# A change to a kernel

A Trainium2 kernel in Tile. Each change is traced through the code before it is run; then its result is given, and at the end why.

## The inputs

From the reference program:

~~~python
kernel_name = 'mk_seq_preln_d2_jaxref_r4_0e266a'
~~~

The reference program's inputs, by name, type and shape:

~~~text
L0_attn_x: float32 [1, 4096, 256]
L0_attn_Wk: float32 [64, 256]
L0_attn_Wv: float32 [64, 256]
L0_attn_Wq: float32 [64, 256]
L0_attn_fast_alpha: float32 []
L0_attn_slow_alpha: float32 []
L0_attn_nm_w1: float32 [128, 64]
L0_attn_nm_b1: float32 [128]
L0_attn_nm_w2: float32 [64, 128]
L0_attn_nm_b2: float32 [64]
L0_attn_ir_w1: float32 [64, 256]
L0_attn_ir_b1: float32 [64]
L0_attn_ir_w2: float32 [1, 64]
L0_attn_ir_b2: float32 [1]
L0_attn_pw: float32 [3, 256]
L0_attn_Wo: float32 [256, 64]
L0_attn_norm_w: float32 [64]
L0_ffn_w_router: float32 [256, 8]
L0_ffn_w1: float32 [8, 256, 1024]
L0_ffn_b1: float32 [8, 1024]
L0_ffn_w2: float32 [8, 1024, 256]
L0_ffn_b2: float32 [8, 256]
L1_attn_time_decay: float32 [256]
L1_attn_time_first: float32 [256]
L1_attn_W_tm: float32 [256, 768]
L1_attn_g1: float32 [256]
L1_attn_b1: float32 [256]
L1_attn_tmk: float32 [1, 1, 256]
L1_attn_tmv: float32 [1, 1, 256]
L1_attn_tmr: float32 [1, 1, 256]
L1_attn_W_cm: float32 [256, 1024]
L1_attn_W_cp: float32 [1024, 256]
L1_attn_g2: float32 [256]
L1_attn_b2: float32 [256]
L1_attn_cmk: float32 [1, 1, 256]
L1_attn_cmr: float32 [1, 1, 256]
L1_ffn_w1_w: float32 [1024, 256]
L1_ffn_w1_s: float32 [1024]
L1_ffn_w2_w: float32 [1024, 256]
L1_ffn_w2_s: float32 [1024]
L1_ffn_h1_w: float32 [1024, 1024]
L1_ffn_h1_s: float32 [1024]
L1_ffn_h2_w: float32 [1024, 1024]
L1_ffn_h2_s: float32 [1024]
L1_ffn_w3_w: float32 [256, 1024]
L1_ffn_w3_s: float32 [256]
~~~

## The kernel

This version passes the check below. Parts that the changes do not touch are left out, as marked.

~~~python
from contextlib import ExitStack
import concourse.bass as bass
import concourse.tile as tile
from concourse import mybir
from concourse.masks import make_identity
from concourse._compat import with_exitstack
F32 = mybir.dt.float32
I32 = mybir.dt.int32
F32R = mybir.dt.float32r
AF = mybir.ActivationFunctionType
ALU = mybir.AluOpType
AX = mybir.AxisListType
P = 128
S = 4096
D = 256
DS = 64
FF = 1024
NE = 8
TB = 512
NB = S // TB
NT = TB // P
PJ = 3 * DS + 3
SL = 256
NSLOT = 2 * S // SL + NE - 1
# ... lines 25 to 39 left out
def mk_seq_kernel(ctx: ExitStack, tc: tile.TileContext, a: dict, out: bass.AP):
    nc = tc.nc
    const = ctx.enter_context(tc.tile_pool(name="const", bufs=1))
    ps = ctx.enter_context(tc.tile_pool(name="ps", bufs=1, space=bass.MemoryType.PSUM))
    def psa(shape, name):
        return ps.tile(shape, F32, tag="a", name=name, bufs=3)
    def psb(shape, name):
        return ps.tile(shape, F32, tag="b", name=name, bufs=3)
    def psc(shape, name):
        return ps.tile(shape, F32, tag="c", name=name, bufs=1)
# ... lines 50 to 54 left out
    dram = ctx.enter_context(tc.tile_pool(name="dram", bufs=1, space=bass.MemoryType.DRAM))
    moe_c = ctx.enter_context(tc.tile_pool(name="moe_c", bufs=1))
    ctx_a = ExitStack()
    ac = ctx_a.enter_context(tc.tile_pool(name="ac", bufs=1))
    X = []
# ... lines 60 to 112 left out
    def bcast(ap, shape):
        return ap.to_broadcast(shape)
    class Plan:
        def __init__(self, steps=()):
            self.steps = list(steps)
        def at(self, time, rank, step):
            self.steps.append((time, rank, len(self.steps), step))
        def run(self):
            for _, _, _, step in sorted(self.steps, key=lambda s: s[:3]):
                step()
    MIX, OUT, FEED, REST = range(4)
# ... lines 124 to 138 left out
    def to_features(src, nt, evac, nm):
        for c in range(2):
            pt = psa([P, nt * P], f"{nm}_pt{c}")
# ... lines 142 to 148 left out
    xe_d = dram.tile([NE * S, D], F32, name="xe_d")
    ys_d = dram.tile([NE * S, D], F32, name="ys_d")
    NF = FF // P
    a1 = ctx_a.enter_context(tc.tile_pool(name="a1", bufs=1))
    a2 = ctx_a.enter_context(tc.tile_pool(name="a2", bufs=2))
# ... lines 154 to 164 left out
    with tc.tile_pool(name="pow", bufs=1) as tmp:
# ... lines 166 to 170 left out
        first = tmp.tile([P, P + 1], F32, name="first")
        nc.gpsimd.memset(first, 0.0)
        nc.gpsimd.memset(first[:, 0:1], 1.0)
        for f in range(2):
            half = slice(f * DS, (f + 1) * DS)
# ... lines 176 to 194 left out
    me = moe_stack.enter_context(tc.tile_pool(name="me", bufs=1, side="right"))
    before = ac.tile([P, NE, NE], F32, name="before")
# ... lines 197 to 218 left out
    run = ac.tile([P, NE], F32, name="run")
# ... lines 220 to 233 left out
    sid = ac.tile([P, NSLOT], F32, name="sid")
    nc.gpsimd.iota(
        sid, pattern=[[1, NSLOT]], base=0, channel_multiplier=0, allow_small_or_imprecise_dtypes=True
    )
    slots = ac.tile([P, NSLOT], F32, name="slots")
# ... lines 239 to 242 left out
    NFULL, FULL = 4, NB - 4
# ... lines 244 to 258 left out
        base=0, channel_multiplier=-1,
    )
    NS2 = SL // P
# ... lines 262 to 268 left out
    plan = Plan()
# ... lines 270 to 286 left out
    def flipped(z, c, nm):
        pt = z["pt"] = psb([P, TB], f"{nm}_pt{c}")
# ... lines 289 to 292 left out
    def project(b):
# ... lines 294 to 304 left out
        def flip(c):
            flipped(y, c, f"xnT_{b}")
        def keep(c):
# ... lines 308 to 339 left out
            y["ph"] = psb([P, TB], f"ph_{b}")
            nc.tensor.matmul(y["ph"], w_nm1, y["vh"], start=True, stop=True)
# ... lines 342 to 448 left out
    def factors(b, i):
# ... lines 450 to 452 left out
        def flip():
# ... lines 454 to 459 left out
        def keep():
# ... lines 461 to 481 left out
            y["pt"] = psb([P, 2, P], f"pt{j}_{t_}")
            for f in range(2):
                nc.tensor.transpose(y["pt"][:, f, :], y["L"][:, f, 0, :], ident)
# ... lines 485 to 574 left out
    def finish(b):
# ... lines 576 to 606 left out
        def neural():
            ns = z["ns"] = a2.tile([DS, TB], F32, tag="ns", name=f"ns_{b}")
            last = memory["ns"]
# ... lines 610 to 631 left out
            on = y["on"] = a1.tile([P, NT, DS], F32, tag="on", name=f"on_{b}")
# ... lines 633 to 640 left out
            nc.vector.tensor_reduce(rm, y["on"], AX.X, ALU.add)
# ... lines 642 to 662 left out
        def add_out(g):
            nc.vector.tensor_tensor(
                X[b][:, 2 * g : 2 * g + 2, :], X[b][:, 2 * g : 2 * g + 2, :], y["px"], ALU.add
            )
        for t, rank, fn in (
            (56, REST, errors), (56.5, REST, offsets), (57, REST, squares), (57.5, REST, scaled),
            (59.5, REST, surprise), (61.5, REST, spread), (60.5, REST, reads), (61.5, REST, reads2),
            (63, MIX, flip_u), (63.5, REST, updates),
            (65, REST, neural), (68, MIX, flip_n), (68.5, REST, add_neural), (70, REST, squares_o),
            (71, REST, roots_o), (73, REST, norm_o), (75, MIX, flip_o), (75.5, REST, keep_o),
            (77, MIX, lambda: out_(0)), (77.5, REST, lambda: add_out(0)),
            (78, MIX, lambda: out_(1)), (78.5, REST, lambda: add_out(1)),
        ):
            plan.at(4 * PACE * b + t, rank, fn)
    def route(b):
        y = {}
        bs = slice(b * NT, (b + 1) * NT)
        sh = [P, NT, NE, NE]
        def mom(i):
            moments(b, y, "ln1", i)
            if i == 3:
                nc.sync.dma_start(
                    out=x1_d[b * TB : (b + 1) * TB, :].rearrange("(i p) d -> p i d", p=P), in_=X[b]
# ... lines 686 to 693 left out
        def flip(c):
            flipped(y, c, f"xr_{b}")
        def keep(c):
            if c == 0:
                y["xT"] = a1.tile([P, 2, TB], F32, tag="xnT", name=f"xrT_{b}")
            nc.scalar.copy(y["xT"][:, c, :], y["pt"])
        def logits():
            y["pl"] = psb([P, NT, NE], f"pl_{b}")
            for i in range(NT):
                for c in range(2):
                    nc.tensor.matmul(
                        y["pl"][:, i, :], y["xT"][:, c, i * P : (i + 1) * P], w_rt[:, c, :],
                        start=(c == 0), stop=(c == 1),
                    )
        def below():
            mx = a2.tile([P, NT], F32, tag="mx", name=f"rmx_{b}")
            nc.vector.tensor_reduce(mx, y["pl"], AX.X, ALU.max)
            y["pr"] = a2.tile([P, NT, NE], F32, tag="rp", name=f"rp_{b}")
            nc.vector.tensor_tensor(
                y["pr"], y["pl"], bcast(mx.unsqueeze(2), [P, NT, NE]), ALU.subtract
# ... lines 714 to 716 left out
        def probs():
            pr = y["pr"]
            sm = a2.tile([P, NT], F32, tag="sm", name=f"rs_{b}")
            nc.vector.tensor_reduce(sm, pr, AX.X, ALU.add)
            nc.vector.reciprocal(sm, sm)
            nc.vector.tensor_tensor(pr, pr, bcast(sm.unsqueeze(2), [P, NT, NE]), ALU.mult)
            y["pj"], y["pi"] = bcast(pr.unsqueeze(2), sh), bcast(pr.unsqueeze(3), sh)
        def equal():
            y["eq"] = a1.tile(sh, F32, tag="eq", name=f"eq_{b}")
            nc.vector.tensor_tensor(y["eq"], y["pj"], y["pi"], ALU.is_equal)
            nc.vector.tensor_tensor(y["eq"], y["eq"], bcast(before.unsqueeze(1), sh), ALU.mult)
        def ranks():
            gt = a1.tile(sh, F32, tag="gt", name=f"gt_{b}")
            nc.vector.tensor_tensor(gt, y["pj"], y["pi"], ALU.is_gt)
            nc.vector.tensor_tensor(gt, gt, y["eq"], ALU.add)
            y["rk"] = a2.tile([P, NT, NE], F32, tag="rk", name=f"rk_{b}")
            nc.vector.tensor_reduce(y["rk"], gt, AX.X, ALU.add)
        def chosen():
            y["mask"] = a2.tile([P, NT, NE], F32, tag="mask", name=f"mask_{b}")
            nc.vector.tensor_scalar(y["mask"], y["rk"], 1.5, None, ALU.is_lt)
            for q in range(2):
                nc.vector.tensor_scalar(sel[:, q, bs, :], y["rk"], float(q), None, ALU.is_equal)
# ... lines 739 to 745 left out
        def places():
            pc = y["pc"]
            pos = a2.tile([P, NT, NE], F32, tag="pos", name=f"pos_{b}")
            for i in range(NT):
                nc.vector.tensor_tensor(pos[:, i, :], pc[:, 0, i, :], run, ALU.add)
                nc.vector.tensor_tensor(run, pc[:, 1, i, :], run, ALU.add)
            sp = a2.tile([P, 2, NT, NE], F32, tag="sp", name=f"sp_{b}")
            nc.vector.tensor_tensor(
                sp, sel[:, :, bs, :], bcast(pos.unsqueeze(1), [P, 2, NT, NE]), ALU.mult
            )
            nc.vector.tensor_reduce(place[:, :, bs], sp, AX.X, ALU.add)
            nc.vector.tensor_copy(placei[:, :, bs], place[:, :, bs])
        def firsts():
            y["sc"] = a2.tile([P, 2, NT], F32, tag="sc", name=f"sc_{b}")
            nc.vector.tensor_scalar(y["sc"], place[:, :, bs], 1.0 / SL, None, ALU.mult)
            si = a2.tile([P, 2, NT], I32, tag="si", name=f"si_{b}")
# ... lines 762 to 773 left out
            after = a2.tile([P, 2 * NT], F32, tag="after", name=f"after_{b}")
# ... lines 775 to 782 left out
        def entries():
            sn = [P, NSLOT, 2 * NT]
            y["en"] = a1.tile(sn, F32, tag="en", name=f"en_{b}")
            nc.vector.tensor_tensor(
                y["en"], bcast(y["nr"].unsqueeze(1), sn), bcast(sid.unsqueeze(2), sn), ALU.is_equal
            )
            nc.vector.tensor_tensor(
                y["en"], y["en"],
                bcast(y["sf"].rearrange("p q i -> p (q i)").unsqueeze(1), sn), ALU.mult,
            )
        def table():
            es = a2.tile([P, NSLOT], F32, tag="es", name=f"es_{b}")
            nc.vector.tensor_reduce(es, y["en"], AX.X, ALU.add)
            nc.vector.tensor_tensor(slots, slots, es, ALU.add)
        def sends(q):
            for i in range(NT):
                t = b * NT + i
                send(
                    nc.gpsimd.indirect_dma_start(
                        out=xe_d,
                        out_offset=bass.IndirectOffsetOnAxis(ap=placei[:, q, t : t + 1], axis=0),
# ... lines 804 to 806 left out
        def gates():
            sg = a2.tile([P, 2, NT, NE], F32, tag="sp", name=f"sg_{b}")
            nc.vector.tensor_tensor(
                sg, sel[:, :, bs, :], bcast(y["pr"].unsqueeze(1), [P, 2, NT, NE]), ALU.mult
            )
            nc.vector.tensor_reduce(gate[:, :, bs], sg, AX.X, ALU.add)
        for t, rank, fn in (
            *((i / 2, REST, lambda i=i: mom(i)) for i in range(NT)), (1.5, REST, roots),
            *((3.5 + i / 2, REST, lambda i=i: norm(i)) for i in range(NT)),
            (6, MIX, lambda: flip(0)), (6.5, REST, lambda: keep(0)),
            (7, MIX, lambda: flip(1)), (7.5, REST, lambda: keep(1)),
            (9, MIX, logits), (9.5, REST, below), (12, REST, exps), (14, REST, probs),
            (15, REST, equal), (16, REST, ranks), (17, REST, chosen), (19, MIX, counts),
            (19.5, REST, places), (20.5, REST, lambda: sends(0)), (21.5, REST, lambda: sends(1)),
            (20.5, REST, firsts), (22, MIX, count_firsts), (22.5, REST, numbers), (23.5, REST, entries),
# ... lines 822 to 824 left out
    def full_slots():
        y = {}
        def pick():
            sh, n = [P, NFULL, NE * NFULL], NE * NFULL
            full = a1.tile([P, NE, NFULL], F32, tag="full", name="full")
            nc.vector.tensor_tensor(full, bcast(run.unsqueeze(2), [P, NE, NFULL]), offs, ALU.subtract)
            nc.vector.tensor_scalar(full, full, float(SL), None, ALU.is_ge)
            full = full.rearrange("p e j -> p (e j)")
            rank = a1.tile([P, n], F32, tag="frank", name="frank")
            nc.vector.tensor_tensor_scan(rank, ones[:, :n], full, 0.0, ALU.mult, ALU.add)
            nc.vector.tensor_tensor(rank, rank, full, ALU.mult)
            at = a1.tile(sh, F32, tag="fat", name="fat")
            nc.vector.tensor_tensor(
                at, bcast(rank.unsqueeze(1), sh), bcast(sid[:, 1 : NFULL + 1].unsqueeze(2), sh),
                ALU.is_equal,
            )
            nc.vector.tensor_tensor(
                at, at, bcast(offs.rearrange("p e j -> p (e j)").unsqueeze(1), sh), ALU.mult
            )
            y["off"] = a1.tile([P, NFULL], F32, tag="foff", name="foff")
            nc.vector.tensor_reduce(y["off"], at, AX.X, ALU.add)
            nc.vector.tensor_copy(offk, y["off"][0:1, :])
            ge = a1.tile([1, NFULL, NE], F32, tag="fge", name="fge")
            nc.vector.tensor_tensor(
                ge, bcast(y["off"][0:1].unsqueeze(2), [1, NFULL, NE]),
                bcast(ebase[0:1].unsqueeze(1), [1, NFULL, NE]), ALU.is_ge,
            )
            es = a1.tile([1, NFULL], F32, tag="fes", name="fes")
            nc.vector.tensor_reduce(es, ge, AX.X, ALU.add)
            nc.vector.tensor_scalar(expk, es, -1.0, None, ALU.add)
        def turn():
            y["pB"] = psb([NSLOT, 1], "pfB")
            nc.tensor.matmul(y["pB"], slots, ones[:, 0:1], start=True, stop=True)
        def marks():
            y["B"] = a1.tile([NSLOT, 1], F32, tag="fB", name="fB")
            nc.vector.tensor_copy(y["B"], y["pB"])
            eq = a1.tile([NSLOT, NFULL], F32, tag="feq", name="feq")
            nc.vector.tensor_scalar(eq, y["off"][:NSLOT, :], y["B"], None, ALU.is_equal)
            y["m"] = a1.tile([NSLOT, 1], F32, tag="fm", name="fm")
            nc.vector.tensor_reduce(y["m"], eq, AX.X, ALU.add)
# ... lines 865 to 867 left out
        def without():
            nr = a1.tile([NSLOT, 1], F32, tag="fnr", name="fnr")
            nc.vector.scalar_tensor_tensor(nr, y["m"], float(2 * NSLOT), y["pc"], ALU.mult, ALU.add)
            nc.vector.tensor_tensor(nr, own_sid[:NSLOT], nr, ALU.subtract)
            nc.vector.tensor_scalar(slots, slots, 0.0, None, ALU.mult)
            nc.vector.tensor_scalar(
                slots[:NSLOT, :], sid[:NSLOT, :], nr, y["B"], ALU.is_equal, ALU.mult
            )
            n = a1.tile([P, 1], F32, tag="fn", name="fn")
            nc.vector.tensor_scalar(n, started["n"], -float(NFULL), None, ALU.add)
            started["n"] = n
        for t, rank, fn in (
            (25.2, REST, pick), (25.3, MIX, turn), (26, REST, marks), (26.5, MIX, before_),
# ... lines 881 to 883 left out
    def gelu(out, x, bias):
        nc.scalar.activation(out, x, AF.Gelu_apprx_tanh, bias=bias)
    def full_slot(k, ups, downs):
        z = {}
        def tokens():
            z["e"] = nc.values_load(expk[0:1, k : k + 1], engines=[on.SP], min_val=0, max_val=NE - 1)
            z["row"] = nc.values_load(
                offk[0:1, k : k + 1], engines=[on.SP], min_val=0, max_val=NE * S - SL
            )
            if k < 2:
                if k == 0:
                    early["xg"] = a1.tile([P, NT, D], F32, tag="xn", name="xg_f")
                z["xg"] = early["xg"][:, NS2 * k : NS2 * (k + 1), :]
            else:
                z["xg"] = a1.tile([P, NS2, D], F32, tag=("vh", "hn")[k - 2], name=f"xg_f{k}")
            nc.sync.dma_start(
                out=z["xg"], in_=xe_d[bass.ds(z["row"], SL), :].rearrange("(i p) d -> p i d", p=P)
            )
        def fetch():
            z["w1"] = a2.tile([P, 2, FF], F32, tag="LY0", name=f"w1_f{k}")
            nc.sync.dma_start(
                out=z["w1"], in_=a["w1"][bass.ds(z["e"], 1)].rearrange("e (c p) h -> p (e c) h", p=P)
            )
            z["b1"] = me.tile([P, NF], F32, tag="b1", name=f"b1_f{k}", bufs=2)
            nc.sync.dma_start(out=z["b1"], in_=a["vecs"][:, bass.ds(z["e"] * NF + OB1, NF)])
            z["b2"] = me.tile([P, D], F32, tag="b2", name=f"b2_f{k}", bufs=2)
            nc.sync.dma_start(
                out=z["b2"], in_=a["b2"][bass.ds(z["e"], 1), :].to_broadcast([P, D])
            )
        def fetch2():
            z["w2"] = a2.tile([P, NF, D], F32, tag="LY0", name=f"w2_f{k}")
            nc.sync.dma_start(
                out=z["w2"],
                in_=a["w2"][bass.ds(z["e"], 1)].rearrange("e (c p) n -> p (e c) n", p=P),
            )
        def flip():
            z["pt"] = psa([P, 2, SL], f"pxg_f{k}")
            for c in range(2):
                for i in range(NS2):
                    nc.tensor.transpose(
                        z["pt"][:, c, i * P : (i + 1) * P], z["xg"][:, i, c * P : (c + 1) * P], ident
                    )
        def keep():
            z["xT"] = me.tile([P, 2, SL], F32, tag="xT", name=f"xgT_f{k}")
            nc.vector.tensor_copy(z["xT"], z["pt"])
        def up(h):
            z["ph", h] = psa([P, SL], f"peh_f{k}_{h}")
            for c in range(2):
                nc.tensor.matmul(
                    z["ph", h], z["w1"][:, c, h * P : (h + 1) * P], z["xT"][:, c, :],
                    start=(c == 0), stop=(c == 1),
                )
        def keep_up(h):
            if h == 0:
                z["hT"] = me.tile([P, NF, SL], F32, tag="hT", name=f"hT_f{k}")
            gelu(z["hT"][:, h, :], z["ph", h], z["b1"][:, h : h + 1])
        def down(i, q):
            if q == 0:
                z["px"] = psa([P, D], f"peo_f{k}_{i}")
            for h in (2 * q, 2 * q + 1):
                nc.tensor.matmul(
                    z["px"], z["hT"][:, h, i * P : (i + 1) * P], z["w2"][:, h, :],
                    start=(h == 0), stop=(h == NF - 1),
                )
        def add(i):
            if i == 0:
                z["y"] = me.tile([P, NS2, D], F32, tag="y", name=f"y_f{k}", bufs=2)
            nc.vector.tensor_tensor(z["y"][:, i, :], z["px"], z["b2"], ALU.add)
        def store():
            nc.sync.dma_start(
                out=ys_d[bass.ds(z["row"], SL), :].rearrange("(i p) d -> p i d", p=P), in_=z["y"]
            )
        plan.at(FULL_AT, REST, tokens)
        if k == 0:
            plan.at(FULL_AT + 0.1, REST, fetch)
            plan.at(FULL_AT + 0.2, REST, fetch2)
        plan.at(ups[0] - 2, MIX, flip)
        plan.at(ups[0] - 1.5, OUT, keep)
        du, dd = (ups[1] - ups[0]) / NF, (downs[1] - downs[0]) / NF
        for h in range(NF):
            plan.at(ups[0] + du * h, FEED, lambda h=h: up(h))
            plan.at(ups[0] + du * (h + 1), OUT, lambda h=h: keep_up(h))
        for i in range(NS2):
            for q in range(NF // 2):
                plan.at(downs[0] + dd * (4 * i + q), FEED, lambda i=i, q=q: down(i, q))
            plan.at(downs[0] + dd * (4 * i + 4), OUT, lambda i=i: add(i))
        plan.at(downs[1] + 0.1, REST, store)
        return fetch, fetch2
# ... lines 972 to 978 stand in the diff
        off = a1.tile([1, NREST], F32, tag="toff", name="off")
        nc.vector.tensor_copy(off, po)
        nc.vector.tensor_copy(t["off"], off)
        sn = [1, NREST, NE]
        ge = a1.tile(sn, F32, tag="tge", name="ge")
        nc.vector.tensor_tensor(
            ge, bcast(off.unsqueeze(2), sn), bcast(ebase[0:1].unsqueeze(1), sn), ALU.is_ge
        )
# ... lines 987 to 997 stand in the diff
    at = (
        ((END - 25, END - 17), (END - 17, END - 5)), ((END - 5, END + 3), (END + 3, END + 12.5)),
        ((END + 13, END + 21), (END + 21, END + 29)), ((END + 29, END + 37), (END + 37, END + 45)),
    )
    plan.at(END + 25.5, REST, table_end)
    loads = [full_slot(k, *at[k]) for k in range(NFULL)]
    for k in range(1, NFULL):
        plan.at(at[k - 1][0][1] + 0.1, REST, loads[k][0])
        plan.at(at[k - 1][1][1] + 0.2, REST, loads[k][1])
    for b in range(NB):
        project(b)
        for i in range(NT):
            factors(b, i)
        finish(b)
        route(b)
    with tc.manual_schedule(engines={on.PE, on.Activation, on.DVE, on.SP}):
        plan.run()
    expi, offi, counti = early["exp"], early["off"], early["n"]
# ... lines 1016 to 1018 left out
    mw = moe_stack.enter_context(tc.tile_pool(name="mw", bufs=2, side="right", reuse_waits="tile"))
    mt = moe_stack.enter_context(tc.tile_pool(name="mt", bufs=2, side="right", reuse_waits="tile"))
# ... lines 1021 to 1025 left out
    flag = moe_c.tile([P, 1], F32, name="flag")
    flagi = moe_c.tile([1, 1], I32, name="flagi")
    FFP = [(nm, src, j, CH // n, n) for nm, src, k, n in FFW for j in range(0, k, CH // n)]
    odd = mt.tile([P, len(FFP)], F32, name="odd", bufs=1)
    def ff_check(plan, time, q):
# ... lines 1031 to 1037 left out
        def differences():
# ... lines 1039 to 1041 left out
            nc.vector.tensor_reduce(
                odd[:, q : q + 1], z["t"].rearrange("p c n -> p (c n)"), AX.X, ALU.max
            )
        for k, step in ((0, load), (11, differences)):
            plan.at(time + k, REST, step)
    def ff_flag():
        nc.vector.tensor_reduce(flag, odd, AX.X, ALU.max)
        pfl = psc([1, P], "pfl")
        nc.tensor.transpose(pfl, flag, ident)
        nc.vector.tensor_reduce(flag[0:1, :], pfl, AX.X, ALU.max)
        nc.vector.tensor_copy(flagi, flag[0:1, :])
    w_tm = rw.tile([P, 2, 3 * D], F32, name="w_tm")
    w_cm = rw.tile([P, 2, FF], F32, name="w_cm")
# ... lines 1055 to 1081 stand in the diff
                    out=z["w1"], in_=a["w1"][bass.ds(e, 1)].rearrange("e (c p) h -> p (e c) h", p=P)
                )
                z["b1"] = mw.tile([P, NF], F32, tag="b1", name=f"b1_{s}", bufs=3)
                nc.sync.dma_start(out=z["b1"], in_=a["vecs"][:, bass.ds(e * NF + OB1, NF)])
                z["e"] = e
                z["b2"] = mw.tile([P, D], F32, tag="b2", name=f"b2_{s}", bufs=3)
                nc.sync.dma_start(out=z["b2"], in_=a["b2"][bass.ds(e, 1), :].to_broadcast([P, D]))
            def fetch2():
                z["w2"] = mw.tile([P, NF, D], F32, tag="w2", name=f"w2_{s}")
                nc.sync.dma_start(
                    out=z["w2"],
                    in_=a["w2"][bass.ds(z["e"], 1)].rearrange("e (c p) n -> p (e c) n", p=P),
                )
# ... lines 1095 to 1119 stand in the diff
                for h in (2 * k, 2 * k + 1):
                    nc.tensor.matmul(
                        z["px"], z["hT"][:, h, i * P : (i + 1) * P], z["w2"][:, h, :],
                        start=(h == 0), stop=(h == NF - 1),
                    )
            def add(i):
                if i == 0:
                    z["y"] = mt.tile([P, NS2, D], F32, tag="y", name=f"y_{s}")
# ... lines 1128 to 1154 stand in the diff
                lambda w=w, nm=nm: nc.sync.dma_start(
                    out=w, in_=a[nm].rearrange("(c p) n -> p c n", p=P)
                ),
            )
        for q in range(len(FFP)):
            ff_check(plan, 12 * q, q)
        plan.at(12 * len(FFP) + 4, REST, ff_flag)
        return plan
    def other_slots(s):
# ... lines 1164 to 1170 stand in the diff
    NI = TC // P
    mhalf = moe_c.tile([P, 2, NI], F32, name="mhalf")
    nc.gpsimd.memset(mhalf, -0.5)
    def root_of(rs, var):
        nc.vector.tensor_scalar(rs, var, LN_EPS, None, ALU.add)
        nc.gpsimd.tensor_tensor(rs, rs, mhalf[:, 0, :], ALU.pow)
    def half_tanh(x):
        nc.scalar.activation(x, x, AF.Tanh, scale=0.5)
    def tokens(d, n):
        return d[n * TC : (n + 1) * TC, :].rearrange("(i p) d -> p i d", p=P)
    TURN = 22
    WHEN = dict(
        load=2, gathers=(-2, -1, 0, 1), combine=12, moments=13, roots=13, norm_a=14, norm_i=14,
# ... lines 1184 to 1189 left out
        up=(57, 58, 60, 61), share_r=60, gate_r=61, down=(66, 67, 68, 69), gated_c=69, total_c=71,
        flip_out=73, result_c=74, done=75,
    )
    def mixing(own, plan):
# ... lines 1194 to 1196 left out
        at = plan.at
# ... lines 1198 to 1223 left out
        def flipped(src, nm):
            pt = psb([P, 2, TC], nm)
            for c in range(2):
                for i in range(NI):
                    nc.tensor.transpose(
                        pt[:, c, i * P : (i + 1) * P], src[:, i, c * P : (c + 1) * P], ident
                    )
            return pt
        def fetch(n):
# ... lines 1233 to 1239 left out
            def gather(q, i):
# ... lines 1241 to 1243 left out
                nc.gpsimd.indirect_dma_start(
                    out=z["yg"][:, q, i, :], out_offset=None, in_=ys_d,
                    in_offset=bass.IndirectOffsetOnAxis(ap=placei[:, q, t : t + 1], axis=0),
# ... lines 1247 to 1252 left out
        def time_mix(n):
# ... lines 1254 to 1288 left out
            def keep_i():
                xiT = z["xiT"] = c2.tile([P, 2, TC], F32, tag="fT", name=f"xiT_{n}")
                for c in range(2):
                    nc.scalar.activation(
                        xiT[:, c, :], z["pi"][:, c, :], AF.Identity, scale=col("g1", c),
                        bias=col("b1", c),
# ... lines 1295 to 1318 left out
            for rank, step in (
                (REST, combine), (REST, moments), (REST, roots), (REST, norm_a), (MIX, flip_a),
                (REST, keep_a), (REST, norm_i), (MIX, flip_i), (REST, keep_i),
            ):
                at(base + WHEN[step.__name__], rank, step)
            for j in range(3):
                at(base + WHEN["project"][j], MIX, lambda j=j: project(j))
                at(base + WHEN["share"][j], REST, lambda j=j: share(j))
                at(base + WHEN["mix"][j], REST, lambda j=j: mix(j))
        def wkv(n):
# ... lines 1329 to 1337 left out
            def keep(nm, y):
                nc.vector.tensor_copy(carry[nm], y[:, :, -1:])
            def maxima():
                m = with_last("wm", "m")
                for h in range(2):
                    nc.vector.tensor_tensor_scan(
                        m[:, h, 1:], bcast(col("wd", h), [P, TC]), z["kvr", 0][:, h, :],
                        carry["m"][:, h, :], ALU.add, ALU.max,
                    )
                keep("m", m)
# ... lines 1348 to 1360 left out
            def sums():
# ... lines 1362 to 1367 left out
                keep("s", s_)
            def logs():
                nc.scalar.activation(z["eb"], z["s"], AF.Ln, bias=eps8)
            def differences():
                bb = with_last("wa", "bb")
                nc.vector.tensor_tensor(bb[:, :, 1:], z["m"][:, :, 1:], z["eb"], ALU.add)
                keep("bb", bb)
# ... lines 1375 to 1402 left out
            def state():
# ... lines 1404 to 1409 left out
                keep("aa", aa)
# ... lines 1411 to 1431 left out
            for rank, step in (
                (REST, maxima), (REST, steps), (REST, decays), (REST, sums), (MIX, logs),
                (REST, differences), (REST, sides), (REST, weights), (REST, gates), (REST, values),
                (REST, state), (REST, total), (REST, divide), (REST, gated), (REST, result),
            ):
                at(base + WHEN[step.__name__], rank, step)
            for q in range(4):
                at(base + WHEN["invert"][q], REST, lambda q=q: invert(q))
        def channel_mix(n, turn):
# ... lines 1441 to 1461 left out
            def flip():
                z["pc"] = flipped(z["xn"], f"xcT_{n}")
            def keep():
# ... lines 1465 to 1479 left out
            def up(g, h):
                pk = z["pk", g, h] = psb([P, 2, TC], f"pcm_{n}_{g}_{h}")
                for u in range(2):
                    j = 4 * g + 2 * u + h
                    for c in range(2):
                        nc.tensor.matmul(
                            pk[:, u, :], w_cm[:, c, j * P : (j + 1) * P], z["xnT"][:, c, :],
                            start=(c == 0), stop=(c == 1),
                        )
            def mix(g, h):
                nc.vector.scalar_tensor_tensor(
                    z["k2"][:, g, h], z["pk", g, h], col("cmk", h),
                    bcast(z["xk"][:, h : h + 1, :], [P, 2, TC]), ALU.mult, ALU.add,
# ... lines 1493 to 1505 left out
            def down(c, half):
                if c == 0 and half == 0:
                    z["pv"] = psc([P, 2, TC], f"pcp_{n}")
                for q in range(NF // 2):
                    g, h, u = half, q // 2, q % 2
                    j = 4 * g + 2 * u + h
                    nc.tensor.matmul(
                        z["pv"][:, c, :], w_cp[:, j, c * P : (c + 1) * P], z["k2"][:, g, h, u, :],
                        start=(half == 0 and q == 0), stop=(half == 1 and q == NF // 2 - 1),
# ... lines 1515 to 1523 left out
                z["py"] = psb([P, NI, D], f"py_{n}")
# ... lines 1525 to 1532 left out
            for rank, name, step in (
                (MIX, "flip_back", flip_back), (REST, "moments_c", moments), (REST, "roots_c", roots),
                (REST, "norm_c", norm), (MIX, "flip_c", flip), (REST, "keep_c", keep),
                (REST, "shares", shares), (REST, "share_r", share_r), (OUT, "gate_r", gate_r),
                (REST, "gated_c", gated), (REST, "total_c", total), (MIX, "flip_out", flip_out),
                (REST, "result_c", result),
            ):
                at(base + WHEN[name], rank, step)
            for (g, h), t in zip(((0, 0), (0, 1), (1, 0), (1, 1)), WHEN["up"]):
                at(base + t, MIX, lambda g=g, h=h: up(g, h))
                for q, step in ((1, mix), (2, relu), (2, square)):
                    at(base + t + q, REST, lambda step=step, g=g, h=h: step(g, h))
            for (c, half), t in zip(((0, 0), (0, 1), (1, 0), (1, 1)), WHEN["down"]):
                at(base + t, MIX, lambda c=c, half=half: down(c, half))
        chunks = []
        for n in range(NC):
            fetch(n)
# ... lines 1550 to 1554 left out
    def ff_norm(cf, at, n, x, time):
# ... lines 1556 to 1572 left out
        for t, step in ((1, moments), (1, roots), (2, norm)):
            at(time + t, REST, step)
        return lambda: z["xn"]
    def ff_split(own, plan):
        d2 = own.enter_context(tc.tile_pool(name="d2", bufs=2, reuse_waits="tile"))
        at = plan.at
        TP = 2 * TC
# ... lines 1580 to 1585 left out
        def halves(tag, shape, nm, bufs=None):
# ... lines 1587 to 1594 left out
        def pair(p, two, base):
            z = {"part": {}}
            def flip(g):
                z["pt"] = psf([P, 2, TC], f"xfT_{two[g][0]}")
                for c in range(2):
                    for i in range(NI):
                        nc.tensor.transpose(
                            z["pt"][:, c, i * P : (i + 1) * P],
                            two[g][1]()[:, i, c * P : (c + 1) * P], ident,
                        )
            def keep(g):
# ... lines 1606 to 1608 left out
                nc.scalar.copy(hi, z["pt"])
                nc.vector.tensor_tensor(lo, z["pt"], hi.bitcast(F32), ALU.subtract)
            def fetch(q):
                w = d2.tile([P, FF], F32R, tag="part", name=f"part_{p}_{q}", bufs=4)
                if q < 4:
                    v = w.rearrange("p (i c n) -> p i c n", i=2, c=2)
                    cut = slice(2 * q * P, 2 * (q + 1) * P)
# ... lines 1616 to 1628 left out
            def first(j):
# ... lines 1630 to 1636 left out
            def layer(l, src, j, half):
                nm = ("sh1", "sh2")[l]
                if half == 0:
                    z[nm, j] = psf([P, TP], f"p{nm}_{p}_{j}")
                for k in range(half * NF // 2, (half + 1) * NF // 2):
                    product(z[nm, j], z["part"][4 + NF * l + j][:, k, :], z[src], k, NF)
            def last(i, ks):
# ... lines 1644 to 1656 left out
            def act(nm, j):
# ... lines 1658 to 1660 left out
                if nm == "h0":
                    sl = d2.tile([P, TP], F32, tag="sl", name=f"sl_{p}_{j}")
                    nc.scalar.activation(sl, z["h0", j, 0], AF.Silu, scale=col("s1", j))
                    nc.vector.scalar_tensor_tensor(
                        h, z["h0", j, 1], col("s2", j), sl, ALU.mult, ALU.mult
# ... lines 1666 to 1677 left out
            def scale(i):
# ... lines 1679 to 1682 left out
                else:
                    nc.vector.tensor_tensor(
                        z["ot", 1], z["two"], bcast(cols("s3").unsqueeze(1), [P, NI, D]), ALU.mult
                    )
            def store(g):
                nc.vector.tensor_tensor(z["ot", g], z["ot", g], z["xo", g], ALU.add)
                nc.sync.dma_start(out=tokens(out, two[g][0]), in_=z["ot", g])
            for g in range(2):
                for rank, step in ((MIX, flip), (REST, keep)):
                    at(max(two[g][2] + 4.5, CUT), rank, lambda step=step, g=g: step(g))
                for t, rank, step in ((44, REST, again), (49, REST, store)):
                    at(base + t + 2 * g, rank, lambda step=step, g=g: step(g))
            for j in range(NF):
                at(base + 6 + j, FEED, lambda j=j: first(j))
                at(base + 7 + j, OUT, lambda j=j: act("h0", j))
                at(base + 7 + j + (1.2 if j < NF - 1 else 0.1), OUT, lambda j=j: split("h0", j))
            for l, src in ((0, "h0"), (1, "sh1")):
                t = base + 14 + 2 * NF * l
                for j in range(NF):
                    for half in range(2):
                        at(
                            t + 2 * j + half, FEED,
                            lambda l=l, src=src, j=j, half=half: layer(l, src, j, half),
                        )
                    at(t + 2 * j + 2, OUT, lambda l=l, j=j: act(("sh1", "sh2")[l], j))
                    at(t + 2 * j + (2.1 if j < NF - 1 else 2), OUT, lambda l=l, j=j: split(("sh1", "sh2")[l], j))
            at(base + 46, FEED, lambda: last(0, range(NF - 2)))
            at(base + 46.5, FEED, lambda: last(1, range(NF - 2)))
            at(base + 47, FEED, lambda: last(0, range(NF - 2, NF)))
            at(base + 47, FEED, lambda: last(1, range(NF - 2, NF)))
            for i in range(2, 2 * NI):
                at(base + 46 + i, FEED, lambda i=i: last(i, range(NF)))
            for i in range(3):
                at(base + (50 if i == 2 else 48), OUT, lambda i=i: scale(i))
            for q in range(4 + 2 * NF + 2):
                at(base + 2 * q + (1.6 if q == 2 else 0.3), MIX, lambda q=q: fetch(q))
        return pair
    def ff_whole(own):
        d1 = own.enter_context(tc.tile_pool(name="d1", bufs=1))
        d2 = own.enter_context(tc.tile_pool(name="d2", bufs=2))
# ... lines 1723 to 1729 left out
        for b in range(NB):
# ... lines 1731 to 1737 left out
            to_features(xn, NT, lambda c, pt: nc.vector.tensor_copy(xnT[:, c, :], pt), f"xgT_{b}")
            cur = d2.tile([P, NF, TB], F32, tag="h", name=f"g0_{b}")
            for j in range(NF):
# ... lines 1741 to 1746 left out
                sl = d2.tile([P, TB], F32, tag="sl", name=f"gl_{b}_{j}")
                nc.scalar.activation(sl, p1, AF.Silu, scale=col("s1", j))
                nc.vector.scalar_tensor_tensor(cur[:, j, :], p2, col("s2", j), sl, ALU.mult, ALU.mult)
# ... lines 1750 to 1769 left out
                nc.gpsimd.tensor_tensor(ot[:, i, :], ot[:, i, :], xb[:, i, :], ALU.add)
            nc.sync.dma_start(
                out=out[b * TB : (b + 1) * TB, :].rearrange("(i p) d -> p i d", p=P), in_=ot
            )
    front = Plan()
    chunks = mixing(ctx_r, front)
    chunks = chunks[1:] + chunks[:1]
    cf = ctx_r.enter_context(tc.tile_pool(name="cf", bufs=1))
    chunks = [(n, x, time, ff_norm(cf, front.at, n, x, time)) for n, x, time in chunks]
    front.steps.sort(key=lambda s: s[:3])
    later = [s for s in front.steps if s[0] >= CUT]
    both = first_slots()
    for t, rank, _, step in front.steps[: len(front.steps) - len(later)]:
# ... lines 1783 to 1790 stand in the diff
        pair = ff_split(own, plan)
        for n, x, time, _ in chunks:
            plan.at(time, REST, lambda n=n, x=x: nc.sync.dma_start(out=tokens(x2_d, n), in_=x()))
        for p in range(NC // 2):
            two = [(n, xn, time) for n, _, time, xn in chunks[2 * p : 2 * p + 2]]
            pair(p, two, two[1][2])
        with tc.manual_schedule():
            plan.run()
    ctx_r.close()
    inexact = nc.values_load(flagi, min_val=0, max_val=1)
    with tc.If(inexact > 0):
        with ExitStack() as own:
            ff_whole(own)
def kernel(**inputs):
# ... lines 1805 to 1814 left out
    def spread(v):
        return _np.broadcast_to(v.reshape(1, -1), (P, v.size))
    A0, M0, A1, M1 = "L0_attn_", "L0_ffn_", "L1_attn_", "L1_ffn_"
    parts = {
# ... lines 1819 to 1824 left out
        "b1e": chunks(g[M0 + "b1"]),
# ... lines 1826 to 1828 left out
        "b1": chunks(g[A1 + "b1"]),
# ... lines 1830 to 1841 left out
    lay = {
        "x": g[A0 + "x"].reshape(S, D),
# ... lines 1844 to 1854 left out
        "w1": g[M0 + "w1"],
# ... lines 1856 to 1874 left out
    out = nc.dram_tensor("out_dram", (S, D), F32, kind="ExternalOutput").ap()
# ... lines 1876 to 1878 left out
    return _np.asarray(r.results[0]["out_dram"]).reshape(1, S, D)
~~~

## The check

Each version is built for the chip and then run in the instruction-level simulator with its race detector on. The run must end, and the outputs must be finite and agree with the reference within bounds. A version can fail by a data race, a semaphore race, a deadlock, NaN or inf, wrong values, a read of memory that it has not written, or a refusal by the build. The simulator fills memory that was never written with NaN and refuses most reads of bytes that still belong to an earlier tile. Tile gives a tile its slot at its first write; tiles of one tag take their slots in the order in which the code first writes them, while other ready work may be reordered; a deadlock over slots is found when the kernel is built.

## Change 1, to the kernel above

~~~diff
--- before.py
+++ after.py
@@ -972,7 +972,7 @@
     def table_end():
         t = dict(
             exp=moe_c.tile([1, NREST], I32, name="expi"), off=moe_c.tile([1, NREST], I32, name="offi"),
-            n=moe_c.tile([1, 1], I32, name="counti"),
+            n=moe_c.tile([1, 1], I32, name="counti"), late=moe_c.tile([1, 1], I32, name="latei"),
         )
         po = psb([1, NREST], "po_t")
         nc.tensor.matmul(po, ones[:, 0:1], slots[:, :NREST], start=True, stop=True)
@@ -987,11 +987,31 @@
         es = a1.tile([1, NREST], F32, tag="tes", name="es")
         nc.vector.tensor_reduce(es, ge, AX.X, ALU.add)
         nc.vector.tensor_scalar(t["exp"], es, -1.0, None, ALU.add)
-        nc.vector.tensor_copy(t["n"], started["n"][0:1, :])
+        n = started["n"][0:1, :]
+        nc.vector.tensor_copy(t["n"], n)
+        sh, few = [1, NHALF, NE], slice(NSURE - NHALF, NSURE)
+        mid = a1.tile([1, NHALF], F32, tag="tmid", name="mid")
+        nc.vector.tensor_scalar(mid, off[:, few], float(P), None, ALU.add)
+        over = a1.tile(sh, F32, tag="tover", name="over")
+        nc.vector.tensor_tensor(
+            over, bcast(run[0:1].unsqueeze(1), sh), bcast(mid.unsqueeze(2), sh), ALU.is_gt
+        )
+        nc.vector.tensor_tensor(over, over, ge[:, few, :], ALU.mult)
+        most = a1.tile([1, NHALF + 1], F32, tag="tmost", name="most")
+        nc.vector.tensor_reduce(most[:, :NHALF], over, AX.X, ALU.max)
+        nc.vector.tensor_tensor(
+            mid, sid[0:1, few], bcast(n, [1, NHALF]), ALU.is_lt
+        )
+        nc.vector.tensor_tensor(most[:, :NHALF], most[:, :NHALF], mid, ALU.mult)
+        nc.vector.tensor_scalar(most[:, NHALF:], n, float(NSURE), None, ALU.is_gt)
+        late = a1.tile([1, 1], F32, tag="tlate", name="late")
+        nc.vector.tensor_reduce(late, most, AX.X, ALU.max)
+        nc.vector.tensor_copy(t["late"], late)
         early.update(t)
     on = mybir.EngineType
     early = {}
     NREST = NSLOT - NFULL
+    NSURE, NHALF = 2 * S // SL + 3 - NFULL, 3
     FULL_AT = 4 * PACE * FULL + ROUTE + 28
     END = 4 * PACE * (NB - 1) + LAST
     full_slots()
@@ -1055,27 +1075,30 @@
     w_cp = rw.tile([P, NF, D], F32, name="w_cp")
     SLOT = 2 * NF
     CUT = 121.5
-    NSURE = 2 * S // SL + 3 - NFULL
     AMONG = ((0, 0.0), (6, 8.3), (7, 9.5), (8, 12.5), (12, 24.5), (22, 3.0 * SLOT))
     def among(t):
         turn, t = t // TURN, t % TURN
         for (t0, at0), (t1, at1) in zip(AMONG, AMONG[1:]):
             if t0 <= t < t1:
                 return 13 * SLOT + 3 * SLOT * turn + at0 + (at1 - at0) * (t - t0) / (t1 - t0)
-    def experts(slots, last):
+    def experts(slots, half, first=0):
         plan = Plan()
-        s0 = slots[0]
+        s0, last = slots[0], slots[-1]
+        def start(s):
+            return SLOT * (min(s, half) - s0) + NF * max(s - half, 0)
         def slot(s):
             z = {}
+            n = 1 if s >= half else NS2
+            sl = n * P
             def fetch():
                 e = nc.values_load(expi[0:1, s : s + 1], engines=[on.SP], min_val=0, max_val=NE - 1)
                 z["row"] = nc.values_load(
                     offi[0:1, s : s + 1], engines=[on.Pool], min_val=0, max_val=NE * S - SL
-                )
+                ) + first
                 z["xg"] = mt.tile([P, NS2, D], F32, tag="xg", name=f"xg_{s}", bufs=3)
                 nc.gpsimd.dma_start(
-                    out=z["xg"],
-                    in_=xe_d[bass.ds(z["row"], SL), :].rearrange("(i p) d -> p i d", p=P),
+                    out=z["xg"][:, :n, :],
+                    in_=xe_d[bass.ds(z["row"], sl), :].rearrange("(i p) d -> p i d", p=P),
                 )
                 z["w1"] = mw.tile([P, 2, FF], F32, tag="w1", name=f"w1_{s}")
                 nc.sync.dma_start(
@@ -1095,25 +1118,25 @@
             def flip():
                 z["pt"] = psa([P, 2, SL], f"pxg_{s}")
                 for c in range(2):
-                    for i in range(NS2):
+                    for i in range(n):
                         nc.tensor.transpose(
                             z["pt"][:, c, i * P : (i + 1) * P], z["xg"][:, i, c * P : (c + 1) * P],
                             ident,
                         )
             def keep():
                 z["xT"] = mt.tile([P, 2, SL], F32, tag="xT", name=f"xgT_{s}")
-                nc.vector.tensor_copy(z["xT"], z["pt"])
+                nc.vector.tensor_copy(z["xT"][:, :, :sl], z["pt"][:, :, :sl])
             def up(h):
                 z["ph", h] = psa([P, SL], f"peh_{s}_{h}")
                 for c in range(2):
                     nc.tensor.matmul(
-                        z["ph", h], z["w1"][:, c, h * P : (h + 1) * P], z["xT"][:, c, :],
+                        z["ph", h][:, :sl], z["w1"][:, c, h * P : (h + 1) * P], z["xT"][:, c, :sl],
                         start=(c == 0), stop=(c == 1),
                     )
             def keep_up(h):
                 if h == 0:
                     z["hT"] = mt.tile([P, NF, SL], F32, tag="hT", name=f"hT_{s}")
-                gelu(z["hT"][:, h, :], z["ph", h], z["b1"][:, h : h + 1])
+                gelu(z["hT"][:, h, :sl], z["ph", h][:, :sl], z["b1"][:, h : h + 1])
             def down(i, k):
                 if k == 0:
                     z["px"] = psa([P, D], f"peo_{s}_{i}")
@@ -1128,27 +1151,29 @@
                 nc.vector.tensor_tensor(z["y"][:, i, :], z["px"], z["b2"], ALU.add)
             def store():
                 nc.gpsimd.dma_start(
-                    out=ys_d[bass.ds(z["row"], SL), :].rearrange("(i p) d -> p i d", p=P), in_=z["y"]
-                )
-            base = SLOT * (s - s0)
+                    out=ys_d[bass.ds(z["row"], sl), :].rearrange("(i p) d -> p i d", p=P),
+                    in_=z["y"][:, :n, :],
+                )
+            base = start(s)
             plan.at(base - SLOT - NF + 0.5 if s > s0 + 1 else s - s0 - 20, REST, fetch)
             plan.at(base - 0.1 if s > s0 + 1 else s - s0 - 20, REST, fetch2)
             plan.at(base - NF + 0.5, MIX, flip)
             plan.at(base - NF + 1, OUT, keep)
+            step = n / NS2
             for h in range(NF):
-                plan.at(base + h, FEED, lambda h=h: up(h))
-                plan.at(base + h + 1, OUT, lambda h=h: keep_up(h))
-            base += SLOT + (NF if s < last else 0)
-            for i in range(NS2):
+                plan.at(base + h * step, FEED, lambda h=h: up(h))
+                plan.at(base + (h + 1) * step, OUT, lambda h=h: keep_up(h))
+            base = start(s + 1) + (step * NF if s + 1 >= half else NF) if s < last else base + NF * step
+            for i in range(n):
                 for k in range(NF // 2):
                     plan.at(base + 4 * i + k, FEED, lambda i=i, k=k: down(i, k))
                 plan.at(base + 4 * i + 4, OUT, lambda i=i: add(i))
-            plan.at(base + NF, REST, store)
+            plan.at(base + 4 * n, REST, store)
         for s in slots:
             slot(s)
         return plan
     def first_slots():
-        plan = experts(range(NSURE), NSURE - 1)
+        plan = experts(range(NSURE), NSURE - NHALF)
         for k, (w, nm) in enumerate(((w_tm, "W_tm"), (w_cm, "W_cm"), (w_cp, "W_cp"))):
             plan.at(
                 40 + 20 * k, REST,
@@ -1164,7 +1189,7 @@
         if s < NREST:
             with tc.If(n_slots > s):
                 with tc.manual_schedule():
-                    experts([s], s).run()
+                    experts([s], NREST).run()
                 other_slots(s + 1)
     TC = 256
     NC = S // TC
@@ -1783,8 +1808,13 @@
         both.at(among(t), rank, step)
     with tc.manual_schedule():
         both.run()
-    n_slots = nc.values_load(counti, min_val=0, max_val=NREST)
-    other_slots(NSURE)
+    late = nc.values_load(early["late"], min_val=0, max_val=1)
+    with tc.If(late > 0):
+        few = range(NSURE - NHALF, NSURE)
+        with tc.manual_schedule():
+            experts(few, few[0], P).run()
+        n_slots = nc.values_load(counti, min_val=0, max_val=NREST)
+        other_slots(NSURE)
     moe_stack.close()
     with ExitStack() as own:
         plan = Plan(later)
~~~

### Trace

1. The diff, in its order.
- `table_end` gains `latei` in `moe_c`, tags `tmid`, `tover`, `tmost`, `tlate` in `a1`, and DVE work on `off`, `ge`, `run`, `sid` and `started["n"]`. `NSURE` moves up and `NHALF = 3` is new.
- `experts` takes `half` and `first`, and gains `start(s)`, per-slot `n` and `sl`.
- `fetch` adds `first` to the row and moves `n` blocks into `xg`.
- `flip`, `keep`, `up`, `keep_up` and `store` work on `sl` columns or `n` blocks (tags `a`, `xT`, `hT`, `y`).
- The times of ups, downs and store change.
- `first_slots` passes `NSURE - NHALF`; `other_slots` passes `NREST`.
- The tail loads `late` and puts the second halves and `other_slots` under `tc.If(late > 0)`.

2. Constants. NSLOT = 32 + 7 = 39, NREST = 35, NSURE = 32 + 3 - 4 = 31, so `few` is 28..30. `table_end` only runs from `plan.run()`, after both names are assigned.

3. `table_end` operands. `run[0:1].unsqueeze(1)` is [1,1,8] broadcast to [1,3,8]; `mid.unsqueeze(2)` broadcasts to the same shape; `ge[:, few, :]` is [1,3,8]. `most[:, :3]` is written by the reduce and `most[:, 3:]` by the `is_gt`, so all four elements exist before the last reduce. `mid` is rewritten only after `over` read it, an order Tile tracks. All are SBUF operands at partition 0, legal for VectorE. The new tiles are a few hundred bytes per partition at most.

4. Does the test select correctly? `run` is used in `pick` as an absolute end (`run - offs >= SL`). For the slot's expert, `run > off + 128` means that second-half rows exist. A lower expert's rows end at or before the next expert base, so it cannot exceed off + 128; a higher one is masked by `ge`. Slots past `n` are masked by `sid < n`, and n > 31 is caught separately. The predicate holds.

5. Rows. The largest second-half row is 8·4096 - 256 + 128, and 128 rows from it end at 32768, the size of `xe_d`. With n = 1 only `xg[:, 0]`, `y[:, 0]` and the first 128 columns of `xT`, `hT` and `pt` are written, and `flip`, `up`, `down(i)` and `store` read only those. No unwritten byte is read.

6. Single-slot call, `experts([s], NREST)`: `start(s)` = 0, ups at 0..7, `keep_up(7)` at 8 with rank OUT, `down(0,0)` at 8 with rank FEED. OUT sorts before FEED, so all of `hT` precedes its readers. That closes.

7. Times in `first_slots` with half = 28. `start(s)` is 16·s up to 28, so start(27) = 432, start(28) = 448, start(29) = 456, start(30) = 464.
- First trips: slot 0 ups at 0..7, downs at 16 + 8 = 24..31; slot 2 ups at 32. Downs of s end before ups of s + 2 begin.
- Middle: slot 14 ups at 224..231, downs at 248..255; slot 16 ups at 256. The same spacing.
- Slot 27: n = 2, step = 1, and s + 1 >= half, so the base is 448 + `step * NF` = 456; downs at 456..463, adds at 460 and 464.
- Slot 28: step = 0.5, ups 448..451.5, base 456 + 4 = 460, downs 460..463, add at 464.
- Slot 29: ups 456..459.5, `keep_up(0)` at 456.5 and the last at 460; downs 468..471.
- Slot 30: ups 464..467.5, downs 464 + 4 = 468..471.
So downs of 27 overlap ups of 29, which no earlier pair does.

8. Does the overlap fit tag `a` (bufs=3)? At 456 `down(0,0)` of 27 takes `px`, then `up(0)` of 29 takes `ph`. At 456.5 `flip` of 30 takes `pt`, filling the third slot. `keep_up(0)` of 29 (OUT) is meant to release the first `ph` before `up(1)` (FEED). With slots taken from a free pool, tag `a` alone would fit, provided that `keep_up(0)` can run.

9. Can it run? `z["hT"] = mt.tile([P, NF, SL], F32, tag="hT", ...)` gives no bufs, and `mt` has `bufs=2`. At 456.5 the two slots hold hT of 27 and hT of 28.
- hT of 27 is read by `z["hT"][:, h, i * P : (i + 1) * P]` in the downs at 456..463.
- hT of 28 is read by downs at 460..463.
The write of hT of 29 by `gelu` at 456.5 therefore needs a release that lies at 463 in the plan.

10. Does PE reach those downs without that write? After `flip` of 30 is kept by DVE, tag `a` holds `px` of 27 (first half) plus two slots. `ph` 0 and `ph` 1 of slot 29 fill them, and neither can be released, since both wait for `gelu` into hT of 29. `up(2)` at 457 is the next first write of tag `a` and finds no slot. The second `px` of 27, first written at 460, comes after `ph` 2..7 of 29; so does `px` of 28.
The cycle: `keep_up(0)` of 29 needs hT of 27 or 28 released; that needs the `px` tiles written at 460; those follow `ph` 2 of 29 in tag order; `ph` 2 needs a slot from `keep_up(0)` or `keep_up(1)` of 29, or from `add(0)` of 27.

11. Could `add(0)` of 27 break it? Its downs at 456..459 need only `px` already held. In the PE order that `tc.manual_schedule()` keeps, `down(0,2)` at 458 is behind the blocked `up(2)` at 457. Were PE free to reorder, `add(0)` would free one slot for `ph` 2, but `ph` 3 would again find none, still ahead of the second `px`. The cycle stays.

12. Could the front steps or the left-out lines loosen this? The mixing steps merged by `among` add work and release no hT or `ph` of these slots. `reuse_waits="tile"` is not described in the printed lines, but no form of waiting makes a third hT slot. The `late` branch, with few = 28..30 and n = 1, has downs of 28 at 8 + 4 = 12..15 and ups of 30 at 16, so it has no such overlap.

13. Weighing: predicate, shapes and bounds hold. The schedule of slot 27, the last whole slot before the half slots, places its downs under the ups of slot 29 while `hT` has two slots. That is independent of the data and of timing, and slot allocation meets it first. The forecast is a deadlock over slots, found while the kernel is built.

Verdict before the run: it deadlocks (chance of passing: 8 in 100).

### Result

The version deadlocked.

~~~text
DeadlockException: Deadlock detected!
Tile b2_30_9810 (needed by I-9811, InstDMACopy from kernel.py::1111) is waiting for a slot of tag 'b2' of pool 'mw' (bufs=3); all of that tag's slots are held by b2_27_9450, b2_28_9603, b2_29_9707.
Tile hT_29_9976 (needed by I-9977, InstActivation from kernel.py::885) is waiting for a slot of tag 'hT' of pool 'mt' (bufs=2); all of that tag's slots are held by hT_27_9709, hT_28_9871.
Tile peh_29_2_9986 (needed by I-9987, InstMatmult from kernel.py::1132) is waiting for a slot of tag 'a' of pool 'ps' (bufs=3); all of that tag's slots are held by peh_29_0_9957, peh_29_1_9978, peo_27_0_9954.
If the tiles on a line above must be live at the same time, raise bufs= for their tag or give some of them another tag.
  line 1906, in kernel: with _tile.TileContext(nc) as tc:
~~~

## Trying a fix

Steps 7 to 10 found it: the message's `hT_29` waits on `hT_27` and `hT_28`, `peh_29_2` on `peh_29_0`, `peh_29_1` and `peo_27_0`. `start` gives slot 28 no room for slot 27's eight downs. `b2_30`, fetched early by the fixed `SLOT`, also needs `b2_27`.

~~~diff
--- before.py
+++ after.py
@@ -1086,5 +1086,5 @@
         s0, last = slots[0], slots[-1]
         def start(s):
-            return SLOT * (min(s, half) - s0) + NF * max(s - half, 0)
+            return SLOT * (min(s, half) - s0) + NF * max(s - half, 0) + (NF if s > half else 0)
         def slot(s):
             z = {}
@@ -1156,5 +1156,5 @@
                 )
             base = start(s)
-            plan.at(base - SLOT - NF + 0.5 if s > s0 + 1 else s - s0 - 20, REST, fetch)
+            plan.at(start(s - 1) - NF + 0.5 if s > s0 + 1 else s - s0 - 20, REST, fetch)
             plan.at(base - 0.1 if s > s0 + 1 else s - s0 - 20, REST, fetch2)
             plan.at(base - NF + 0.5, MIX, flip)
~~~

Slot 29's ups move to 464, after slot 27's downs at 456 to 463; slot 28's downs at 468 to 471 precede slot 30's ups at 472. Slots 29 and 30 share 476 to 479, holding two `hT` and two `px`, which fits. The fetch of slot 30 moves to 456.5, so SP waits for `b2_27` no longer than in earlier slots. Left-out mixing steps and values in the unrun `late` branch remain the risk. Chance of passing: 82 in 100.

The patched version passed the check.

The run confirms that the two hunks together build and pass; neither was tested alone, and the patched version was not run on a chip. The patch cures the fault, giving up the overlap of slot 27's downs with slot 29's ups and starting slots 29 and 30 each 8 later. By the printed times, adding `NF // 2` and moving slot 27's downs to 452 would also separate those downs from slot 29's ups.

## Why change 1 failed

The rule that decides is that tiles of one tag are first written in code order and each needs a free slot; it comes from the check's text. Before the change, the uniform spacing `SLOT * (s - s0)` ended the downs of s before the ups of s + 2.

The early fetch hides a second knot. In the failing version `fetch` of 30 stands at 464 - 24 + 0.5 = 440.5, ahead of `fetch2` of 28 at 447.9 on the sync queue. The fetch waits for `add(1)` of 27 at 464. The downs of 28 start at 460 and need the w2 behind that fetch, and on PE they stand ahead of the downs of 27 at 461 to 463. By this count it is a cycle by itself; no run tested it alone.

Under `tc.manual_schedule()`, a DMA that waits for a slot holds back what follows on its queue, so there a prefetch may not pass a load that its own release needs. Slot 30's later start, from the first hunk alone, already puts its fetch at 448.5, behind 447.9; the second hunk makes it 456.5.

On a chip. The build stops while the instructions are being ordered, so no program exists and nothing reaches a chip.

The trace in hindsight. The forecast was right, by the reported cause. Step 9 decided it, with steps 7, 10 and 11: they set the two slots of `hT` against the overlap and followed it into tag `a`.

The `b2` line was missed: the trace never set `fetch` of 30 against `fetch2` of 28, though the lines that set both times were printed in the diff. Step 12 left open what `reuse_waits="tile"` and the left-out mixing lines do. The result settles that doubt: the knot stands with them in place, and the patched version passes with them unchanged.

To carry over. When some stages of a software-pipelined plan are shortened, recompute at the boundary between long and short stages the first write of each tag against the last read of the tile whose slot it needs. Include the prefetches, whose order on one queue shifts with the same times.
